# A change to a kernel

A Trainium2 kernel in raw Bass. Each change is traced through the code before it is run; then its result is given, and at the end why.

## The inputs

From the reference program:

~~~python
kernel_name = 'mk_gnn_ffn_d2_gnn_r8_d1d545'
~~~

The reference program's inputs, by name, type and shape:

~~~text
x: float32 [1024, 512]
src: int32 [17408]
dst: int32 [17408]
L0_gnn_Wq: float32 [512, 512]
L0_gnn_bq: float32 [512]
L0_gnn_Wk: float32 [512, 512]
L0_gnn_bk: float32 [512]
L0_gnn_Wv: float32 [512, 512]
L0_gnn_bv: float32 [512]
L0_ffn_gate_w: float32 [512, 8]
L0_ffn_gate_b: float32 [8]
L0_ffn_w1: float32 [8, 512, 256]
L0_ffn_b1: float32 [8, 256]
L0_ffn_w2: float32 [8, 256, 512]
L0_ffn_b2: float32 [8, 512]
L1_gnn_W1: float32 [512, 1024]
L1_gnn_b1: float32 [1024]
L1_gnn_W2: float32 [1024, 512]
L1_gnn_b2: float32 [512]
L1_gnn_eps: float32 [1]
L1_ffn_Wq: float32 [512, 512]
L1_ffn_bq: float32 [512]
L1_ffn_Wk: float32 [512, 512]
L1_ffn_bk: float32 [512]
L1_ffn_Wv: float32 [512, 512]
L1_ffn_bv: float32 [512]
L1_ffn_Wo: float32 [512, 512]
L1_ffn_bo: float32 [512]
L1_ffn_g1: float32 [512]
L1_ffn_beta1: float32 [512]
L1_ffn_g2: float32 [512]
L1_ffn_beta2: float32 [512]
L1_ffn_Wg: float32 [512, 8]
L1_ffn_bg: float32 [8]
L1_ffn_W1: float32 [8, 512, 256]
L1_ffn_b1: float32 [8, 256]
L1_ffn_W2: float32 [8, 256, 512]
L1_ffn_b2: float32 [8, 512]
~~~

## The kernel

This version passes the check below. Parts that the changes do not touch are left out, as marked.

~~~python
import concourse.bass as bass
from concourse import mybir
F32 = mybir.dt.float32
F32R = mybir.dt.float32r
F16 = mybir.dt.float16
I32 = mybir.dt.int32
U32 = mybir.dt.uint32
ALU = mybir.AluOpType
ACT = mybir.ActivationFunctionType
X_AXIS = mybir.AxisListType.X
Copy, Identity = ACT.Copy, ACT.Identity
P = 128
def ds(i, n=1):
    return bass.ds(i, n)
def build(nc, a, out, ctx):
    N, D = a["x"].shape
    NE = a["src"].shape[0]
    NT, KT = N // P, D // P
    HALF = N // 2
    EC = NE // P
    NEXP, _, HID = a["L0_ffn_w1"].shape
    HB = HID // P
# ... lines 23 to 29 stand in the diff
    def const(name, shape, dt):
        size = 2 if dt == F16 else 4
        for s in shape[1:]:
            size *= s
        t = nc.alloc_sbuf_tensor_at(name, shape, dt, offset=place[0])
        place[0] += (size + 31) // 32 * 32
        return t
    ident = const("ident", [P, P], F32)
    ident16 = const("ident16", [P, P], F16)
    ident1024 = const("ident1024", [P, P], F16)
    earlier = const("earlier", [P, P], F32)
    spare = const("spare", [P, 1], F32)
    index_s = const("index_s", [P, 2, 4], U32)
    count_s = const("count_s", [P, 2, 4], F32)
    stats = const("stats", [P, NT, 6], F32)
    mv = const("mv", [P, NT, 2], F32)
    ve, rstd, inv, sq = (const(n, [P, NT], F32) for n in ("ve", "rstd", "inv", "sq"))
    bq0 = const("bq0", [P, KT], F32)
    bk0 = const("bk0", [P, KT], F32)
    b1_0 = const("b1_0", [P, NEXP * HB], F32)
    gb1 = const("gb1", [P, GB], F32)
    bq1 = const("bq1", [P, KT], F32)
    bq1s = const("bq1s", [P, KT], F32)
    bk1 = const("bk1", [P, KT], F32)
    bv1 = const("bv1", [P, KT], F32)
# ... lines 55 to 62 stand in the diff
    row0 = const("row0", [P, D], F32)
    gates = const("gates", [P, NT, NEXP], F32)
# ... lines 65 to 71 stand in the diff
    RAW = const("RAW", [P, 4, D], F32)
    WH = const("WH", [P, 8, D], F32R)
    wl_offset = place[0]
    WL = const("WL", [P, 8, D], F32R)
    X = const("X", [P, NT, D], F32)
    A0 = place[0]
    K = 1024
    def f(t):
        return t.bitcast(F32)
    def arena(name, shape, dt, kb):
        return nc.alloc_sbuf_tensor_at(name, shape, dt, offset=A0 + int(kb * K))
    XTH = arena("XTH", [P, KT, N], F32R, 0)
    XTL = arena("XTL", [P, KT, N], F32R, 16)
    SR = arena("SR", [P, NT, N], F32, 0)
    QH = arena("QH", [P, KT, N], F32R, 32)
    QL = arena("QL", [P, KT, N], F32R, 48)
    KH = arena("KH", [P, KT, N], F32R, 64)
    KL = arena("KL", [P, KT, N], F32R, 80)
    VH = arena("VH", [P, NT, D], F32R, 96)
# ... lines 91 to 97 stand in the diff
    src_i = arena("src_i", [P, EC], I32, 120)
    dst_i = arena("dst_i", [P, EC], I32, 121)
    junk = arena("junk", [P, 2, 4, P], F32, 122)
# ... lines 101 to 105 left out
    index = arena("index", [P, EC], U32, 132)
# ... lines 107 to 109 left out
    HF = arena("HF", [P, HB, N], F32, 48)
    HH = arena("HH", [P, 2, HB, N], F32R, 56)
    HL = arena("HL", [P, 2, HB, N], F32R, 72)
    cmp4 = arena("cmp4", [P, 2, NT, NEXP, NEXP], F32, 88)
    XNH = arena("XNH", [P, NT, D], F32R, 48)
    XNL = arena("XNL", [P, NT, D], F32R, 64)
    CG = arena("CG", [P, 2, N], F32, 80)
    CGH = arena("CGH", [P, 2, N], F32R, 88)
    CGL = arena("CGL", [P, 2, N], F32R, 96)
# ... lines 119 to 127 stand in the diff
    AP_ = arena("AP_", [P, 4, N], F32, -16)
    CXH = WH[:, 4:6, :].rearrange("p a b -> p (a b)")
    CXL = WH[:, 6:8, :].rearrange("p a b -> p (a b)")
    VF = nc.alloc_sbuf_tensor_at("VF", [P, 2, HALF], F32, offset=wl_offset + 4 * D * 4)
# ... lines 132 to 134 left out
    PS = nc.alloc_psum_tensor("PS", [P, 8, 512], F32)
    def banks(b, n=2):
        return PS[:, b:b + n, :].rearrange("p a b -> p (a b)")
    tables = [nc.dram_tensor(f"edge_table{r}", (N * N + P, 1), F32, kind="Internal").ap() for r in range(TABLES)]
    counts_d = nc.dram_tensor("counts", (N, N), F32, kind="Internal").ap()
    x_d = nc.dram_tensor("x_saved", (P, NT * D), F32, kind="Internal").ap()
# ... lines 141 to 149 left out
    staged, scattered = sem("staged"), [sem(f"scattered{r}") for r in range(TABLES)]
    raw_in = [sem(f"raw_in{s}") for s in range(4)]
    w_hi, w_ready = sem("w_hi"), sem("w_ready")
    gw_hi, gw_ready = sem("gw_hi"), sem("gw_ready")
    def stage_semaphores(stage, names, **rings):
        one = {n: sem(f"{stage}_{n}") for n in names.split()}
        more = {n: [sem(f"{stage}_{n}{i}") for i in range(k)] for n, k in rings.items()}
        return {**one, **more}
# ... lines 158 to 167 stand in the diff
    wq = {0: a["L0_gnn_Wq"], 1: a["L1_ffn_Wq"]}
    wk = {0: a["L0_gnn_Wk"], 1: a["L1_ffn_Wk"]}
    def colblock(w, n):
        return w.rearrange("(k p) n -> p k n", p=P)[:, :, ds(n * P, P)]
# ... lines 172 to 179 left out
    def three_pass(pe, outs, lh, ll, rh, rl, first, last):
        for lhs, rhs, j in ((lh, rh, 0), (lh, rl, 1), (ll, rh, 2)):
            for o, r in zip(outs, rhs):
                got = pe.matmul(o, lhs, r, start=first and j == 0, stop=last and j == 2)
        return got
# ... lines 185 to 188 left out
    def _(sp):
        def wait(s, value):
            sp.wait_ge(s, value)
            if not isinstance(value, int):
                sp.nop(nofuse=True)
# ... lines 194 to 228 left out
        def moe_load(u0, w1, w2):
# ... lines 230 to 239 left out
            with sp.Fori(0, NEXP - 1) as m:
                load_w1(m + 1, u0 + 2 + 4 * m, 2)
                load_w2(m, u0 + 4 + 4 * m, 0)
            load_w2(NEXP - 1, u0 + 4 * NEXP - 2, 2)
# ... lines 244 to 250 stand in the diff
                             tables[r][ds(t * P * N, P * N), :].rearrange("(p f) o -> p (f o)", p=P)).then_inc(A["c_in"][par], 16)
        def count_out(t, par):
            sp.dma_start(counts_d[ds(t * P, P), :], CT[:, par, 0, :]).then_inc(A["stored"], 16)
# ... lines 254 to 256 left out
        with sp.Fori(0, NT // 2 - 1) as i:
            for par in range(2):
                wait(A["summed"], 2 * i + par + 1)
# ... lines 260 to 270 left out
        for par in range(2):
# ... lines 272 to 280 left out
        with sp.Fori(0, 2) as g:
# ... lines 282 to 286 left out
        sp.dma_start(row0[:, :], a["L1_ffn_bo"].partition_broadcast(P)).then_inc(row0c_in, 16)
        def att_load(hp, j):
            n = ("L1_ffn_Wk", "L1_ffn_Wq", "L1_ffn_Wv", "L1_ffn_Wo")[j]
            if j < 3:
# ... lines 291 to 302 stand in the diff
            wait(G["yfree"][b], 4)
# ... lines 304 to 316 stand in the diff
        for j, n in enumerate(("L1_ffn_g1", "L1_ffn_beta1", "L1_ffn_g2", "L1_ffn_beta2")):
            sp.dma_start(rows1[:, j, :], a[n].partition_broadcast(P)).then_inc(rows1_in, 16)
        moe_load(U_MOE1, a["L1_ffn_W1"], a["L1_ffn_W2"])
        for t in range(NT):
            wait(F["done"], t + 1)
            sp.dma_start(out[t * P:(t + 1) * P, :], X[:, t, :]).then_inc(F["out"], 16)
        wait(F["out"], 16 * NT)
    @block.gpsimd
    def _(gp):
        def wait(s, value):
            gp.wait_ge(s, value)
            if not isinstance(value, int):
                gp.nop(nofuse=True)
# ... lines 330 to 339 left out
        gp.affine_select(out=earlier[:, :], in_=earlier[:, :], compare_op=ALU.is_gt, fill=1.0,
                         base=0, pattern=[[-1, P]], channel_multiplier=1).then_inc(setup, 1)
        gp.affine_select(out=lower[:, :, :], in_=lower[:, :, :], compare_op=ALU.is_gt, fill=0.0,
                         base=0, pattern=[[1, NEXP], [-1, NEXP]], channel_multiplier=0).then_inc(setup, 1)
        gp.iota(spare[:, :], pattern=[[0, 1]], base=N * N, channel_multiplier=1,
                allow_small_or_imprecise_dtypes=True).then_inc(setup, 1)
        for r in range(TABLES):
            wait(tables_clear[r], 32)
        with gp.Fori(0, QUADS // 2) as i:
            for par in range(2):
                q = 2 * i + par
                wait(edges_ready, q + 1)
# ... lines 352 to 362 stand in the diff
                gp.tensor_scalar(RAW[:, raw, :], RAW[:, raw, :], DH ** -0.5, None, ALU.mult).then_inc(B["scaled"], 1)
                wait(B["scaled"], scaled + 1)
            wh = WH[:, slot, :] if wh is None else wh
            wl = WL[:, slot, :] if wl is None else wl
            gp.tensor_copy(wh, RAW[:, raw, :]).then_inc(w_hi, 1)
            wait(w_hi, u + 1)
            gp.tensor_tensor(wl, RAW[:, raw, :], f(wh), ALU.subtract).then_inc(w_ready, 1)
        wait(w_ready, U_FFN0)
        wait(Q0["ps"], 8)
        for b in range(HB):
            split(U_FFN0 + b, U_FFN0 // 4, b, b)
# ... lines 374 to 384 stand in the diff
            if not skip_first:
                for b in range(HB):
                    split(u0 + b, u0 // 4, b, b)
            def pair(half, par, last=False):
                m = 2 * half + par
                if not last:
                    wait(M["h_ps"], which * (HB * NEXP) + 2 * m)
                    for b in range(HB):
                        split(u0 + 2 + 4 * m + b, u0 // 4 + m, 2 + b, 2 * (1 - par) + b)
                wait(M["w2used"][par], which * (NEXP // 2) + half)
# ... lines 395 to 407 left out
        for par in range(2):
# ... lines 409 to 417 left out
        def att_split(hp, j):
            if j == 0:
                wait(B["k_ps"], 2 * hp)
            elif j == 1:
                wait(B["q_ps"], 2 * hp)
            elif j == 2:
                wait(B["v_ps"], 2 * hp)
            elif hp >= 2:
                wait(B["y_ps"], NT * (hp - 1))
            u = U_ATT + 4 * hp + j
            if j == 3:
                split(u, u // 4, j, j, wh=WO[hp % 2][0], wl=WO[hp % 2][1])
            else:
                split(u, u // 4, j, j, scaled=hp if j == 1 else None)
        def normalise(i):
            wait(B["rden"], i + 1)
            gp.tensor_scalar(AP_[:, i % 4, :], AP_[:, i % 4, :], rden[:, i % 4:i % 4 + 1], None,
                             ALU.mult).then_inc(B["norm"], 1)
        for j in range(4):
            att_split(0, j)
# ... lines 438 to 452 stand in the diff
    def _(act):
        def wait(s, value):
            act.wait_ge(s, value)
            if not isinstance(value, int):
                act.nop(nofuse=True)
        def copy(dst, src, s, **kw):
            act.activation(dst, src, Copy, **kw).then_inc(s, 1)
# ... lines 460 to 474 left out
        with act.Fori(0, 2) as i:
            for j in range(4):
                n = 2 * i + j // 2
                dst, bias = ((QH, bq0), (KH, bk0))[j % 2]
                wait(Q0["ps"], 4 * i + j + 1)
                act.activation(dst[:, ds(n), :].rearrange("p a n -> p (a n)"), banks(2 * (j % 2)), Identity,
                               bias=bias[:, ds(n)]).then_inc(Q0["hi"], 1)
# ... lines 482 to 507 left out
        p_hi(NT // 2 - 1, 1)
        def moe(turn, which):
# ... lines 510 to 516 stand in the diff
            def hidden(half, par):
                e = 2 * half + par
                for b in range(HB):
                    act.wait_ge(M["h_ps"], which * (HB * NEXP) + 2 * e + b + 1)
                    wait(M["hl"], which * (HB * NEXP) + 2 * e)
                    act.activation(HF[:, b, :], banks(2 * b), ACT.Gelu,
                                   bias=b1[:, ds(2 * e + b)]).then_inc(M["gelu"][b], 1)
                    act.wait_ge(M["gelu"][b], which * NEXP + e + 1)
# ... lines 525 to 532 stand in the diff
                hidden(i, 1)
                hidden(i + 1, 0)
# ... lines 535 to 538 left out
        for t in range(NT):
            act.wait_ge(LN["xn"], NT * 2 + t + 1)
            copy(XNH[:, t, :], XN[:, t, :], G["hi"])
# ... lines 542 to 549 left out
        with act.Fori(0, 2) as g:
            for n in range(4):
                act.wait_ge(G["h_ps"], 4 * g + n + 1)
                wait(G["ml"][n % 2], 2 * g + n // 2)
                act.activation(MF[:, n % 2, :], banks(2 * (n % 2)), ACT.Relu,
                               bias=gb1[:, ds(4 * g + n)]).then_inc(G["relu"][n % 2], 1)
                act.wait_ge(G["relu"][n % 2], 2 * g + n // 2 + 1)
                copy(MH[:, n, :], MF[:, n % 2, :], G["mh"])
        root(3)
        transposed(2)
        act.wait_ge(B["bq"], 3)
        def q_hi(hp, half, bank=7):
# ... lines 562 to 568 stand in the diff
            for h in range(2):
                r = slice(h * DH, (h + 1) * DH)
                act.activation(AK[r, hp % 2, h, half * HALF:(half + 1) * HALF], PS[r, bank, :], Identity,
                               bias=bk1[r, hp:hp + 1]).then_inc(B["k_hi"], 1)
        def v_copy(hp, half, bank=7):
            act.wait_ge(B["v_ps"], 2 * hp + half + 1)
            copy(VF[:, half, :], PS[:, bank, :], B["v_f"])
        def v_hi(hp, half, bank=7):
            act.wait_ge(B["vt_ps"], 2 * hp + half + 1)
            copy(AV[:, hp % 2, :, 4 * half:4 * half + 4, 0:DH],
                 PS[:, bank, :].rearrange("p (t h c) -> p h t c", t=4, h=2), B["v_hi"])
        def head_exp(i):
            act.wait_ge(B["mx"], i + 1)
            if i >= 4:
                act.wait_ge(B["t_ps"][1], i - 3)
            act.activation(AP_[:, i % 4, :], banks(2 * (i % 2)), ACT.Exp, bias=neg_max[:, i % 4:i % 4 + 1],
                           accum_out=denom[:, i % 4:i % 4 + 1]).then_inc(B["exp"], 1)
# ... lines 586 to 592 left out
        def context_hi(g):
            hp, c, h = g // 4, (g // 2) % 2, g % 2
            act.wait_ge(B["pv_ps"][1], g + 1)
            if hp:
                act.wait_ge(B["y_ps"], NT * (hp - 1) + 4 * c + 4)
            r = slice(h * DH, (h + 1) * DH)
            act.activation(CXH[r, c * HALF:(c + 1) * HALF], PS[0:DH, 6, :], Identity,
                           bias=BVA[0:DH, h, hp:hp + 1]).then_inc(B["cx_hi"], 1)
        for half in range(2):
            k_hi(0, half, 4 + half)
            q_hi(0, half, 6 + half)
        for half in range(2):
            v_copy(0, half, half)
        for half in range(2):
# ... lines 607 to 629 stand in the diff
        root(5)
    @block.vector
    def _(v):
        def lo(dst, src, hi, s):
            v.tensor_tensor(dst, src, f(hi), ALU.subtract).then_inc(s, 1)
        def lo_biased(dst, src, bias, hi, s):
            v.scalar_tensor_tensor(out=dst, in0=src, scalar=bias, in1=f(hi), op0=ALU.add, op1=ALU.subtract).then_inc(s, 1)
        def layernorm(turn, src, dst):
            done = [turn * (2 * NT + 5)]
# ... lines 639 to 725 left out
        v.tensor_tensor(X[:, :, :], X[:, :, :], row0[:, :].unsqueeze(1).to_broadcast([P, NT, D]), ALU.add).then_inc(Q0["bias"], 1)
# ... lines 727 to 767 left out
        v.wait_ge(A["done"][0], NT // 2)
        v.wait_ge(A["done"][1], NT // 2)
        def moe(turn, which, acc):
# ... lines 771 to 784 stand in the diff
            if which == 0:
                own(v.tensor_reduce(out=gsum[:, :], in_=gtmp[:, :, :], axis=X_AXIS, op=ALU.max))
                v.wait_ge(M["gate_dve"], steps[0])
                v.tensor_tensor(gtmp[:, :, :], gtmp[:, :, :], wide(gsum[:, :]), ALU.subtract).then_inc(M["shifted"], 1)
                v.wait_ge(M["g_exp"], 1)
                own(v.tensor_reduce(out=gsum[:, :], in_=gtmp[:, :, :], axis=X_AXIS, op=ALU.add))
                v.wait_ge(M["gate_dve"], steps[0])
                own(v.reciprocal(gsum[:, :], gsum[:, :]))
                v.wait_ge(M["gate_dve"], steps[0])
# ... lines 794 to 797 left out
            other = gtmp[:, :, :].unsqueeze(2).to_broadcast(shape)
# ... lines 799 to 877 left out
                v.tensor_tensor(X[:, t, :], X[:, t, :], PS[:, 4 + t % 4, :], ALU.add).then_inc(G["yfree"][t % 4], 1)
        for b in range(4):
            v.wait_ge(G["yfree"][b], 4)
        layernorm(3, X, XN)
        v.tensor_scalar(bq1s[:, :], bq1[:, :], DH ** -0.5, None, ALU.mult).then_inc(B["bq"], 1)
        for h in range(2):
            v.tensor_copy(BVA[0:DH, h, :], bv1[h * DH:(h + 1) * DH, :]).then_inc(B["bq"], 1)
        transposed(2)
        v.wait_ge(row0c_in, 16)
        v.tensor_tensor(XN[:, :, :], XN[:, :, :], row0[:, :].unsqueeze(1).to_broadcast([P, NT, D]), ALU.add).then_inc(B["bias"], 1)
        v.wait_ge(B["bias"], 1)
        v.wait_ge(B["bq"], 3)
# ... lines 890 to 904 stand in the diff
            lo(AV[:, hp % 2, :, t, DH:P], PS[:, bank, :].rearrange("p (t h c) -> p h t c", t=4, h=2),
               AV[:, hp % 2, :, t, 0:DH], B["v_lo"])
        def maximum(i):
            v.wait_ge(B["s_ps"], i + 1)
            v.tensor_reduce(out=neg_max[:, i % 4:i % 4 + 1], in_=banks(2 * (i % 2)), axis=X_AXIS, op=ALU.max,
                            negate=True).then_inc(B["mx"], 1)
        def denominator(i):
            v.wait_ge(B["exp"], i + 1)
            v.reciprocal(rden[:, i % 4:i % 4 + 1], denom[:, i % 4:i % 4 + 1]).then_inc(B["rden"], 1)
# ... lines 914 to 918 left out
        def context_lo(g):
# ... lines 920 to 922 left out
            lo_biased(CXL[r, q], PS[0:DH, 6, :], BVA[0:DH, h, hp:hp + 1], CXH[r, q], B["cx_lo"])
            v.wait_ge(B["cx_lo"], 2 * g + 1)
            v.tensor_tensor(CXL[r, q], PS[DH:P, 6, :], f(CXL[r, q]), ALU.add).then_inc(B["cx_lo"], 1)
        def output(hp, t, bank=7):
            v.wait_ge(B["y_ps"], NT * hp + t + 1)
            v.tensor_tensor(XN[:, t, :], XN[:, t, :], PS[:, bank, :], ALU.add).then_inc(B["yfree"], 1)
        for half in range(2):
            k_lo(0, half, 4 + half)
            q_lo(0, half, 6 + half)
# ... lines 932 to 958 stand in the diff
        for t in range(3, NT):
            output(KT - 1, t, 7 if t == 3 else t - 4)
        v.wait_ge(B["yfree"], NT * KT)
        def gain(g, b, g_done, b_done):
            for t in range(NT):
                v.tensor_tensor(XN[:, t, :], XN[:, t, :], rows1[:, g, :], ALU.mult).then_inc(g_done, 1)
            for t in range(NT):
                v.wait_ge(g_done, t + 1)
                v.tensor_tensor(XN[:, t, :], XN[:, t, :], rows1[:, b, :], ALU.add).then_inc(b_done, 1)
# ... lines 968 to 978 left out
            v.tensor_tensor(X[:, t, :], X[:, t, :], XN[:, t, :], ALU.add).then_inc(F["done"], 1)
    @block.tensor
    def _(pe):
        def transposes(turn, src, ready, before):
            for t in range(NT):
# ... lines 984 to 986 left out
                for k in range(KT):
                    got = pe.transpose(PS[:, t % 2, k * P:(k + 1) * P], src[:, t, k * P:(k + 1) * P], ident[:, :])
# ... lines 989 to 991 left out
        def columns(b, slot, th=XTH, tl=XTL):
            for k in range(KT):
                got = three_pass(pe, two_banks(b), wblk(WH, slot, k), wblk(WL, slot, k), halves(th, k), halves(tl, k),
# ... lines 995 to 1018 left out
        for par in range(2):
# ... lines 1020 to 1028 left out
        for par in range(2):
            pe.wait_ge(keyrow_used[par], QUADS // 2)
        for t in range(NT):
# ... lines 1032 to 1034 left out
            for k in range(KT):
                got = three_pass(pe, two_banks(4 + 2 * (t % 2)), QH[:, k, q], QL[:, k, q], halves(KH, k), halves(KL, k),
                                 k == 0, k == KT - 1)
            got.then_inc(Q0["s_ps"], 1)
        def p_transposes(half, par):
            pe.wait_ge(A["exp"], 2 * half + par + 1)
            pe.wait_ge(A["t_lo"][par], half)
            for k in range(NT):
                got = pe.transpose(banks(4 + 2 * par)[:, k * P:(k + 1) * P], PR[:, par, k * P:(k + 1) * P], ident[:, :])
            got.then_inc(A["t_ps"][par], 1)
        def values(half, par):
            pe.wait_ge(A["t_lo"][par], half + 1)
            pe.wait_ge(A["done"][par], half)
            for k in range(NT):
                got = three_pass(pe, [PS[:, par, :]], PTH[:, par, k * P:(k + 1) * P], PTL[:, par, k * P:(k + 1) * P],
# ... lines 1050 to 1061 left out
        values(NT // 2 - 1, 1)
        def moe(turn, which, ready, before, u0):
            transposes(turn, XN, ready, before)
# ... lines 1065 to 1076 stand in the diff
                    pe.wait_ge(w_ready, u0 + 1 + b if first else u0 + 4 * e - 1 + b)
                    pe.wait_ge(M["gelu"][b], which * NEXP + e)
                    columns(2 * b, 2 * par + b).then_inc(M["h_ps"], 1)
            def outputs(half, par, last=False):
                m = 2 * half + par
                pe.wait_ge(w_ready, u0 + 4 * NEXP if last else u0 + 4 * m + 6)
                pe.wait_ge(M["hl"], which * (HB * NEXP) + 2 * m + 2)
                for t in range(NT):
                    pe.wait_ge(M["yfree"][t % 4], which * (2 * NEXP) + 2 * m + t // 4)
                    for b in range(HB):
                        got = three_pass(pe, [PS[:, 4 + t % 4, :]], HH[:, par, b, t * P:(t + 1) * P],
                                         HL[:, par, b, t * P:(t + 1) * P], [WH[:, 4 + 2 * par + b, :]],
                                         [WL[:, 4 + 2 * par + b, :]], b == 0, b == HB - 1)
                    if t < NT - 1:
                        got.then_inc(M["y_ps"], 1)
                    else:
                        got.then_inc(M["w2used"][par], 1)
            hidden(0, 0, first=True)
            pe.wait_ge(M["gates"], which + 1)
# ... lines 1096 to 1106 stand in the diff
                hidden(i, 1)
                outputs(i, 0)
                hidden(i + 1, 0)
# ... lines 1110 to 1114 left out
        for b in range(4):
            pe.wait_ge(M["yfree"][b], 2 * NEXP)
        for t in range(NT):
# ... lines 1118 to 1121 left out
            for k in range(KT):
                got = three_pass(pe, two_banks(2 * k), XNH[:, t, k * P:(k + 1) * P], XNL[:, t, k * P:(k + 1) * P],
# ... lines 1124 to 1126 left out
        with pe.Fori(0, 2) as g:
# ... lines 1128 to 1134 left out
            for t in range(NT):
                pe.wait_ge(G["yfree"][t % 4], 2 * g + t // 4)
                for n in range(4):
                    got = three_pass(pe, [PS[:, 4 + t % 4, :]], MH[:, n, t * P:(t + 1) * P], ML[:, n, t * P:(t + 1) * P],
# ... lines 1139 to 1141 left out
        def project(slot, half, bank):
            q = slice(half * HALF, (half + 1) * HALF)
            for k in range(KT):
                got = three_pass(pe, [PS[:, bank, :]], wblk(WH, slot, k), wblk(WL, slot, k), [XTH[:, k, q]], [XTL[:, k, q]],
                                 k == 0, k == KT - 1)
            return got
        def project_k(hp, half, bank=7):
            pe.wait_ge(w_ready, U_ATT + 4 * hp + 1)
            project(0, half, bank).then_inc(B["k_ps"], 1)
        def project_q(hp, half, bank=7):
            pe.wait_ge(w_ready, U_ATT + 4 * hp + 2)
            project(1, half, bank).then_inc(B["q_ps"], 1)
        def project_v(hp, half, bank=7):
            pe.wait_ge(w_ready, U_ATT + 4 * hp + 3)
            project(2, half, bank).then_inc(B["v_ps"], 1)
        def transpose_v(hp, half, bank=7):
            pe.wait_ge(B["v_f"], 2 * hp + half + 1)
            for t in range(4):
                got = pe.transpose(PS[:, bank, t * P:(t + 1) * P], VF[:, half, t * P:(t + 1) * P], ident[:, :])
            got.then_inc(B["vt_ps"], 1)
        def head_scores(i):
            hp, m = i // (2 * NT), i % (2 * NT)
            h, t = (m // 4) % 2, 4 * (m // 8) + m % 4
# ... lines 1165 to 1179 stand in the diff
            for half in range(2):
                if i:
                    pe.wait_ge(B["t_lo"][half], i)
                for k in range(4):
                    c = 4 * half + k
                    got = pe.transpose(PS[:, 4 + half, k * P:(k + 1) * P], AP_[:, i % 4, c * P:(c + 1) * P], ident[:, :])
                got.then_inc(B["t_ps"][half], 1)
        def head_values(g, half):
# ... lines 1188 to 1194 left out
            for k in range(4 * half, 4 * half + 4):
                if k:
                    pe.matmul(PS[0:DH, 6, :], AV[:, hp % 2, h, k, 0:DH], APL[:, k, :], start=False, stop=False)
                got = pe.matmul(PS[:, 6, :], AV[:, hp % 2, h, k, :], APH[:, k, :], start=k == 0, stop=k == NT - 1)
                if not k:
                    got = pe.matmul(PS[0:DH, 6, :], AV[:, hp % 2, h, k, 0:DH], APL[:, k, :], start=False, stop=False)
            got.then_inc(B["pv_ps"][half], 1)
        def output(hp, t, bank=7):
            if t == 0:
                pe.wait_ge(w_ready, U_ATT + 4 * hp + 4)
            pe.wait_ge(B["cx_lo"], 8 * hp + 4 * (t // 4) + 4)
            q = slice(t * P, (t + 1) * P)
            three_pass(pe, [PS[:, bank, :]], CXH[:, q], CXL[:, q], [WO[hp % 2][0]], [WO[hp % 2][1]],
                       True, True).then_inc(B["y_ps"], 1)
        for half in range(2):
            pe.wait_ge(TR["done"], NT * 2 + 4 * half + 4)
            project_k(0, half, 4 + half)
            project_q(0, half, 6 + half)
        for half in range(2):
            project_v(0, half, half)
        for half in range(2):
            transpose_v(0, half, 2 + half)
# ... lines 1217 to 1279 stand in the diff
                bank7(hp, m)
                if m % 4 == 3:
                    head_values(i // 4, 0)
        head_values(4 * KT - 1, 1)
        pe.wait_ge(B["yfree"], NT * (KT - 1) + 3)
        for t in range(3, NT):
            output(KT - 1, t, 7 if t == 3 else t - 4)
        moe(3, 1, F["n1"], 0, U_MOE1)
_INS = ["x", "src", "dst"] + ["L0_gnn_" + n for n in ("Wq", "bq", "Wk", "bk", "Wv", "bv")] + \
# ... lines 1289 to 1308 left out
~~~

## The check

Each version is built for the chip and then run in the instruction-level simulator with its race detector on. The run must end, and the outputs must be finite and agree with the reference within bounds. A version can fail by a data race, a semaphore race, a deadlock, NaN or inf, wrong values, a read of memory that it has not written, or a refusal by the build. The simulator fills memory that was never written with NaN and refuses most reads of bytes that still belong to an earlier tile.

## Change 1, to the kernel above

~~~diff
--- before.py
+++ after.py
@@ -23,7 +23,7 @@
     GB = a["L1_gnn_W1"].shape[1] // P
     NH, DH = 8, D // 8
     NEG = 1000000.0
-    TABLES = 4
+    TABLES = 2
     QUADS = EC // 4
     assert EC % 4 == 0 and HB == 2 and GB == 8 and NT == 8 and KT == 4
     place = [((nc.sbuf_base + 31) // 32) * 32]
@@ -55,8 +55,7 @@
     BVA = const("BVA", [P, 2, KT], F32)
     b1_1 = const("b1_1", [P, NEXP * HB], F32)
     gw = const("gw", [P, 2, KT, NEXP], F32)
-    gwh = const("gwh", [P, 2, KT, NEXP], F32R)
-    gwl = const("gwl", [P, 2, KT, NEXP], F32R)
+    gws = const("gws", [P, 2, KT, 2 * NEXP], F32R)
     gbias = const("gbias", [P, 2, NEXP], F32)
     eps1 = const("eps1", [P, 2], F32)
     b2 = const("b2", [NEXP, 2, D], F32)
@@ -65,7 +64,7 @@
     gtmp = const("gtmp", [P, NT, NEXP], F32)
     gsum = const("gsum", [P, NT], F32)
     lower = const("lower", [P, NEXP, NEXP], F32)
-    gatesT = const("gatesT", [NEXP, N], F32)
+    gatesT = const("gatesT", [2 * NEXP, N], F32)
     neg_max = const("neg_max", [P, 4], F32)
     denom = const("denom", [P, 4], F32)
     rden = const("rden", [P, 4], F32)
@@ -91,7 +90,7 @@
     VL = arena("VL", [P, NT, D], F32R, 112)
     XN0 = arena("XN0", [P, NT, D], F32, 96)
     zeros = arena("zeros", [P, 2048], F32, 112)
-    CT = arena("CT", [P, 2, TABLES, N], F32, 32)
+    CT = arena("CT", [P, 2, 4, N], F32, 32)
     PR = arena("PR", [P, 2, N], F32, 64)
     PTH = arena("PTH", [P, 2, N], F32R, 72)
     PTL = arena("PTL", [P, 2, N], F32R, 80)
@@ -119,9 +118,9 @@
     MF = arena("MF", [P, 2, N], F32, 80)
     MH = arena("MH", [P, 4, N], F32R, 48)
     ML = arena("ML", [P, 4, N], F32R, 64)
-    AQ = arena("AQ", [P, 2, 2, N], F32R, 48)
+    AQH = arena("AQH", [P, 2, N], F32R, 48)
+    AQL = arena("AQL", [P, 2, N], F32R, 56)
     AK = arena("AK", [P, 2, 2, N], F32R, 64)
-    AKL = arena("AKL", [P, 2, N], F32R, 80)
     AV = arena("AV", [P, 2, 2, NT, P], F32R, 88)
     APH = arena("APH", [P, NT, HALF], F32R, 104)
     APL = arena("APL", [P, NT, HALF], F32R, 120)
@@ -158,10 +157,10 @@
     LN = stage_semaphores("norm", "dve var root xn")
     TR = stage_semaphores("xt", "ps hi done")
     Q0 = stage_semaphores("qkv0", "ps hi v_ps v_hi v_done s_ps s_done bias", lo=2)
-    A = stage_semaphores("att0", "sum1 summed penalty m1 m2 mx exp rden stored", c_in=2, t_ps=2, t_hi=2, t_lo=2, av_ps=2, done=2)
+    A = stage_semaphores("att0", "summed penalty m1 m2 mx exp rden stored", c_in=2, t_ps=2, t_hi=2, t_lo=2, av_ps=2, done=2)
     M = stage_semaphores("moe", "lg_ps gate_dve shifted g_exp gates gt_ps gt g_ps acc h_ps hh hl y_ps", w2used=2, gelu=2, yfree=4)
     G = stage_semaphores("gnn", "hi lo eps diag chi clo ps rt_hi rt_lo h_ps mh y_ps featsum", c_in=2, relu=2, ml=2, yfree=4)
-    B = stage_semaphores("att1", "bq scaled q_ps q_hi q_lo k_ps k_hi k_lo k_twice v_ps v_f vt_ps v_hi v_lo s_ps mx exp rden norm "
+    B = stage_semaphores("att1", "bq scaled q_ps q_hi q_lo k_ps k_hi k_lo q_twice v_ps v_f vt_ps v_hi v_lo s_ps mx exp rden norm "
                          "cx_hi cx_lo y_ps yfree bias x_saved x_back", t_ps=2, t_hi=2, t_lo=2, pv_ps=2)
     row0c_in = sem("row0c_in")
     F = stage_semaphores("fin", "g1 n1 g2 n2 done out")
@@ -244,7 +243,7 @@
         for b in range(HB):
             load(U_FFN0 + b, raw3(b), a["L0_ffn_w1"][0].rearrange("(k p) h -> p k h", p=P)[:, :, b * P:(b + 1) * P], b, None)
         for r in range(TABLES):
-            wait(scattered[r], 16 * QUADS)
+            wait(scattered[r], 32 * QUADS)
         def count_in(t, par):
             for r in range(TABLES):
                 sp.dma_start(CT[:, par, r, :],
@@ -291,12 +290,12 @@
                 load(U_ATT + 4 * hp + j, raw3(j), colblock(a[n], hp), j, None)
             else:
                 load(U_ATT + 4 * hp + j, RAW[:, j, :], a[n][hp * P:(hp + 1) * P, :], j, None)
-        def keys_twice(hp):
-            for half in range(2):
-                wait(B["k_hi"], 4 * hp + 2 * half + 2)
-                q = slice(half * HALF, (half + 1) * HALF)
-                sp.dma_start(f(AK[DH:P, hp % 2, 0, q]), f(AK[0:DH, hp % 2, 0, q])).then_inc(B["k_twice"], 16)
-                sp.dma_start(f(AK[0:DH, hp % 2, 1, q]), f(AK[DH:P, hp % 2, 1, q])).then_inc(B["k_twice"], 16)
+        def queries_twice(hp, half):
+            wait(B["q_lo"], 4 * hp + 2 * half + 2)
+            q = slice(half * HALF, (half + 1) * HALF)
+            for t in (AQH, AQL):
+                sp.dma_start(f(t[DH:P, 0, q]), f(t[0:DH, 0, q])).then_inc(B["q_twice"], 16)
+                sp.dma_start(f(t[0:DH, 1, q]), f(t[DH:P, 1, q])).then_inc(B["q_twice"], 16)
         for j in range(4):
             att_load(0, j)
         for b in range(4):
@@ -304,13 +303,15 @@
         sp.dma_start(x_d[:, :], X[:, :, :].rearrange("p t d -> p (t d)")).then_inc(B["x_saved"], 16)
         for j in range(3):
             att_load(1, j)
-        keys_twice(0)
+        queries_twice(0, 0)
+        queries_twice(0, 1)
         for hp in range(KT - 1):
             att_load(hp + 1, 3)
             if hp + 2 < KT:
                 for j in range(3):
                     att_load(hp + 2, j)
-            keys_twice(hp + 1)
+            queries_twice(hp + 1, 0)
+            queries_twice(hp + 1, 1)
         wait(B["t_ps"][1], 2 * NT * KT)
         sp.dma_start(X[:, :, :].rearrange("p t d -> p (t d)"), x_d[:, :]).then_inc(B["x_back"], 16)
         wait(B["y_ps"], NT * KT)
@@ -352,11 +353,12 @@
                 gp.tensor_copy(index_s[:, par, :], index[:, ds(4 * q, 4)]).then_inc(staged, 1)
                 gp.tensor_copy(count_s[:, par, :], count[:, ds(4 * q, 4)]).then_inc(staged, 1)
                 wait(staged, 2 * q + 2)
-                for r in range(TABLES):
-                    wait(scattered[r], 16 * q)
+                for c in range(4):
+                    r = c % TABLES
+                    wait(scattered[r], 32 * q + 16 * (c // TABLES))
                     gp.indirect_dma_start(
-                        out=tables[r], out_offset=bass.IndirectOffsetOnAxis(ap=index_s[:, par, r:r + 1], axis=0),
-                        in_=count_s[:, par, r:r + 1], in_offset=None, compute_op=ALU.add).then_inc(scattered[r], 16)
+                        out=tables[r], out_offset=bass.IndirectOffsetOnAxis(ap=index_s[:, par, c:c + 1], axis=0),
+                        in_=count_s[:, par, c:c + 1], in_offset=None, compute_op=ALU.add).then_inc(scattered[r], 16)
         def split(u, turn, raw, slot, scaled=None, wh=None, wl=None):
             wait(raw_in[raw], 16 * (turn + 1))
             if scaled is not None:
@@ -374,11 +376,8 @@
         with gp.Fori(0, NT // 2) as i:
             for par in range(2):
                 t = 2 * i + par
-                wait(A["c_in"][par], 64 * i + 64)
-                gp.tensor_tensor(CT[:, par, 0, :], CT[:, par, 0, :], CT[:, par, 1, :], ALU.add).then_inc(A["sum1"], 1)
-                gp.tensor_tensor(CT[:, par, 2, :], CT[:, par, 2, :], CT[:, par, 3, :], ALU.add).then_inc(A["sum1"], 1)
-                wait(A["sum1"], 2 * t + 2)
-                gp.tensor_tensor(CT[:, par, 0, :], CT[:, par, 0, :], CT[:, par, 2, :], ALU.add).then_inc(A["summed"], 1)
+                wait(A["c_in"][par], 32 * i + 32)
+                gp.tensor_tensor(CT[:, par, 0, :], CT[:, par, 0, :], CT[:, par, 1, :], ALU.add).then_inc(A["summed"], 1)
                 wait(A["summed"], t + 1)
                 gp.tensor_scalar(CT[:, par, 1, :], CT[:, par, 0, :], 1.0, NEG, ALU.min, ALU.mult).then_inc(A["penalty"], 1)
         def moe_split(which, u0, skip_first):
@@ -438,15 +437,16 @@
         for j in range(3):
             att_split(1, j)
         normalise(0)
+        normalise(1)
         for hp in range(KT):
             for m in range(2 * NT):
                 i = 2 * NT * hp + m
-                if i + 1 < 2 * NT * KT:
-                    normalise(i + 1)
+                if i + 2 < 2 * NT * KT:
+                    normalise(i + 2)
                 if m == 9 and hp + 1 < KT:
                     att_split(hp + 1, 3)
-                if m in (10, 12, 13) and hp + 2 < KT:
-                    att_split(hp + 2, (10, 12, 13).index(m))
+                if m in (10, 14, 15) and hp + 2 < KT:
+                    att_split(hp + 2, (10, 14, 15).index(m))
         wait(B["y_ps"], NT * KT)
         moe_split(1, U_MOE1, False)
     @block.scalar
@@ -510,7 +510,11 @@
             transposed(turn)
             if which == 0:
                 act.wait_ge(cols_in, 16 * 13)
-                copy(gwh[:, :, :, :], gw[:, :, :, :], gw_hi)
+                copy(gws[:, :, :, 0:NEXP], gw[:, :, :, :], gw_hi)
+            for half in range(2):
+                act.wait_ge(M["lg_ps"], 2 * which + half + 1)
+                copy(gatesT[:, half * HALF:(half + 1) * HALF], PS[0:2 * NEXP, 4 + half, :], M["gt"])
+            if which == 0:
                 act.wait_ge(M["shifted"], 1)
                 act.activation(gtmp[:, :, :], gtmp[:, :, :], ACT.Exp).then_inc(M["g_exp"], 1)
             b1 = (b1_0, b1_1)[which]
@@ -525,8 +529,8 @@
                     act.wait_ge(M["w2used"][par], which * (NEXP // 2) + half)
                     copy(HH[:, par, b, :], HF[:, b, :], M["hh"])
             def transposed_gates():
-                act.wait_ge(M["gt_ps"], which + 1)
-                copy(gatesT[:, :], PS[0:NEXP, 4:6, :].rearrange("p a b -> p (a b)"), M["gt"])
+                act.wait_ge(M["gt_ps"], 2 * which + 2)
+                copy(gatesT[0:NEXP, :], PS[0:NEXP, 4:6, :].rearrange("p a b -> p (a b)"), M["gt"])
             hidden(0, 0)
             transposed_gates()
             with act.Fori(0, NEXP // 2 - 1) as i:
@@ -562,7 +566,7 @@
             act.wait_ge(B["q_ps"], 2 * hp + half + 1)
             for h in range(2):
                 r = slice(h * DH, (h + 1) * DH)
-                act.activation(AQ[r, hp % 2, h, half * HALF:(half + 1) * HALF], PS[r, bank, :], Identity,
+                act.activation(AQH[r, h, half * HALF:(half + 1) * HALF], PS[r, bank, :], Identity,
                                bias=bq1s[r, hp:hp + 1]).then_inc(B["q_hi"], 1)
         def k_hi(hp, half, bank=7):
             act.wait_ge(B["k_ps"], 2 * hp + half + 1)
@@ -607,23 +611,24 @@
             v_hi(0, half, 2 + half)
         act.wait_ge(B["x_saved"], 16)
         head_exp(0)
+        head_exp(1)
         for hp in range(KT):
             for m in range(2 * NT):
                 i = 2 * NT * hp + m
-                if i + 1 < 2 * NT * KT:
-                    head_exp(i + 1)
+                if i + 2 < 2 * NT * KT:
+                    head_exp(i + 2)
                 head_hi(i)
                 if m % 4 == 0 and i:
                     context_hi(i // 4 - 1)
                 if hp + 1 < KT:
-                    if m in (2, 3):
-                        k_hi(hp + 1, m - 2)
-                    if m in (6, 7):
-                        q_hi(hp + 1, m - 6)
+                    if m in (1, 3):
+                        k_hi(hp + 1, m // 2)
+                    if m in (5, 13):
+                        q_hi(hp + 1, m // 8)
+                    if m in (7, 9):
+                        v_copy(hp + 1, m // 8)
                     if m in (10, 11):
-                        v_copy(hp + 1, m - 10)
-                    if m in (14, 15):
-                        v_hi(hp + 1, m - 14)
+                        v_hi(hp + 1, m - 10)
         context_hi(4 * KT - 1)
         root(4)
         moe(3, 1)
@@ -771,14 +776,17 @@
             transposed(turn)
             if which == 0:
                 v.wait_ge(gw_hi, 1)
-                lo(gwl[:, :, :, :], gw[:, :, :, :], gwh[:, :, :, :], gw_ready)
-            v.wait_ge(M["lg_ps"], which * NT + NT)
-            steps = [10 * which]
+                lo(gws[:, :, :, NEXP:2 * NEXP], gw[:, :, :, :], gws[:, :, :, 0:NEXP], gw_ready)
+            v.wait_ge(M["gt_ps"], 2 * which + 1)
+            steps = [11 * which]
             def own(ins):
                 ins.then_inc(M["gate_dve"], 1)
                 steps[0] += 1
-            own(v.tensor_tensor(gtmp[:, :, :], PS[:, 7, 0:NT * NEXP].rearrange("p (t e) -> p t e", t=NT),
+            lg = PS[:, 7, 0:NT * 2 * NEXP].rearrange("p (t j e) -> p t j e", t=NT, j=2)
+            own(v.tensor_tensor(gtmp[:, :, :], lg[:, :, 1, :],
                             gbias[:, which, :].unsqueeze(1).to_broadcast([P, NT, NEXP]), ALU.add))
+            v.wait_ge(M["gate_dve"], steps[0])
+            own(v.tensor_tensor(gtmp[:, :, :], lg[:, :, 0, :], gtmp[:, :, :], ALU.add))
             v.wait_ge(M["gate_dve"], steps[0])
             def wide(t):
                 return t.unsqueeze(2).to_broadcast([P, NT, NEXP])
@@ -890,15 +898,15 @@
         def q_lo(hp, half, bank=7):
             q = slice(half * HALF, (half + 1) * HALF)
             for h in range(2):
-                r, other = slice(h * DH, (h + 1) * DH), slice((1 - h) * DH, (2 - h) * DH)
+                r = slice(h * DH, (h + 1) * DH)
                 v.wait_ge(B["q_hi"], 4 * hp + 2 * half + h + 1)
-                lo_biased(AQ[other, hp % 2, h, q], PS[r, bank, :], bq1s[r, hp:hp + 1], AQ[r, hp % 2, h, q], B["q_lo"])
+                lo_biased(AQL[r, h, q], PS[r, bank, :], bq1s[r, hp:hp + 1], AQH[r, h, q], B["q_lo"])
         def k_lo(hp, half, bank=7):
             q = slice(half * HALF, (half + 1) * HALF)
             for h in range(2):
-                r = slice(h * DH, (h + 1) * DH)
+                r, other = slice(h * DH, (h + 1) * DH), slice((1 - h) * DH, (2 - h) * DH)
                 v.wait_ge(B["k_hi"], 4 * hp + 2 * half + h + 1)
-                lo_biased(AKL[r, hp % 2, q], PS[r, bank, :], bk1[r, hp:hp + 1], AK[r, hp % 2, h, q], B["k_lo"])
+                lo_biased(AK[other, hp % 2, h, q], PS[r, bank, :], bk1[r, hp:hp + 1], AK[r, hp % 2, h, q], B["k_lo"])
         def v_lo(hp, half, bank=7):
             v.wait_ge(B["v_hi"], 2 * hp + half + 1)
             t = slice(4 * half, 4 * half + 4)
@@ -932,27 +940,29 @@
         for half in range(2):
             v_lo(0, half, 2 + half)
         maximum(0)
+        maximum(1)
         denominator(0)
-        maximum(1)
+        maximum(2)
+        denominator(1)
         for hp in range(KT):
             for m in range(2 * NT):
                 i = 2 * NT * hp + m
+                if i + 3 < 2 * NT * KT:
+                    maximum(i + 3)
                 if i + 2 < 2 * NT * KT:
-                    maximum(i + 2)
-                if i + 1 < 2 * NT * KT:
-                    denominator(i + 1)
+                    denominator(i + 2)
                 head_lo(i)
-                if hp and m in (0, 1, 4, 5, 8):
-                    output(hp - 1, 3 + (0, 1, 4, 5, 8).index(m))
-                if m in (9, 12, 13):
-                    output(hp, (9, 12, 13).index(m))
+                if hp and m in (0, 2, 4, 6, 8):
+                    output(hp - 1, 3 + m // 2)
+                if m in (12, 14, 15):
+                    output(hp, (12, 14, 15).index(m))
                 if hp + 1 < KT:
-                    if m in (2, 3):
-                        k_lo(hp + 1, m - 2)
-                    if m in (6, 7):
-                        q_lo(hp + 1, m - 6)
-                    if m in (14, 15):
-                        v_lo(hp + 1, m - 14)
+                    if m in (1, 3):
+                        k_lo(hp + 1, m // 2)
+                    if m in (5, 13):
+                        q_lo(hp + 1, m // 8)
+                    if m in (10, 11):
+                        v_lo(hp + 1, m - 10)
                 if m % 4 == 0 and i:
                     context_lo(i // 4 - 1)
         context_lo(4 * KT - 1)
@@ -1065,12 +1075,22 @@
             pe.wait_ge(TR["done"], NT * (turn + 1))
             if which == 0:
                 pe.wait_ge(gw_ready, 1)
+            for half in range(2):
+                q = slice(half * HALF, (half + 1) * HALF)
+                o = PS[0:2 * NEXP, 4 + half, :]
+                for k in range(KT):
+                    both, hi = gws[:, which, k, :], gws[:, which, k, 0:NEXP]
+                    if k:
+                        pe.matmul(o[0:NEXP, :], hi, XTL[:, k, q], start=False, stop=False)
+                    got = pe.matmul(o, both, XTH[:, k, q], start=k == 0, stop=k == KT - 1)
+                    if not k:
+                        pe.matmul(o[0:NEXP, :], hi, XTL[:, k, q], start=False, stop=False)
+                got.then_inc(M["lg_ps"], 1)
             for t in range(NT):
-                q = slice(t * P, (t + 1) * P)
-                for k in range(KT):
-                    got = three_pass(pe, [PS[:, 7, t * NEXP:(t + 1) * NEXP]], XTH[:, k, q], XTL[:, k, q],
-                                     [gwh[:, which, k, :]], [gwl[:, which, k, :]], k == 0, k == KT - 1)
-                got.then_inc(M["lg_ps"], 1)
+                pe.wait_ge(M["gt"], 3 * which + t // 4 + 1)
+                got = pe.transpose(PS[:, 7, t * 2 * NEXP:(t + 1) * 2 * NEXP], gatesT[:, t * P:(t + 1) * P],
+                                   ident[0:2 * NEXP, 0:2 * NEXP])
+            got.then_inc(M["gt_ps"], 1)
             def hidden(half, par, first=False):
                 e = 2 * half + par
                 for b in range(HB):
@@ -1096,11 +1116,11 @@
             for t in range(NT):
                 got = pe.transpose(PS[0:NEXP, 4 + t // 4, (t % 4) * P:(t % 4 + 1) * P], gates[:, t, :], ident[:, :])
             got.then_inc(M["gt_ps"], 1)
-            pe.wait_ge(M["gt"], which + 1)
+            pe.wait_ge(M["gt"], 3 * which + 3)
             for t in range(NT):
                 if t >= 4:
                     pe.wait_ge(M["acc"], which * NT + t - 3)
-                pe.matmul(PS[:, 4 + t % 4, :], gatesT[:, t * P:(t + 1) * P], b2[:, which, :],
+                pe.matmul(PS[:, 4 + t % 4, :], gatesT[0:NEXP, t * P:(t + 1) * P], b2[:, which, :],
                           start=True, stop=True).then_inc(M["g_ps"], 1)
             pe.wait_ge(M["acc"], which * NT + NT)
             with pe.Fori(0, NEXP // 2 - 1) as i:
@@ -1165,15 +1185,14 @@
             if i >= 2:
                 pe.wait_ge(B["exp"], i - 1)
             if m == 0:
-                pe.wait_ge(B["q_lo"], 4 * hp + 4)
                 pe.wait_ge(B["k_lo"], 4 * hp + 4)
-                pe.wait_ge(B["k_twice"], 64 * hp + 64)
-            q, r = slice(t * P, (t + 1) * P), slice(h * DH, (h + 1) * DH)
-            cols = [slice(n * HALF, (n + 1) * HALF) for n in range(2)]
-            for n in range(2):
-                pe.matmul(PS[:, 2 * (i % 2) + n, :], AQ[:, hp % 2, h, q], AK[:, hp % 2, h, cols[n]], start=True, stop=False)
-            for n in range(2):
-                got = pe.matmul(PS[:, 2 * (i % 2) + n, :], AQ[r, hp % 2, h, q], AKL[r, hp % 2, cols[n]], start=False, stop=True)
+            if m % 8 == 0:
+                pe.wait_ge(B["q_twice"], 128 * hp + 64 * (m // 8) + 64)
+            q = slice(t * P, (t + 1) * P)
+            for lhs in (AQH, AQL):
+                for n in range(2):
+                    got = pe.matmul(PS[:, 2 * (i % 2) + n, :], lhs[:, h, q], AK[:, hp % 2, h, n * HALF:(n + 1) * HALF],
+                                    start=lhs is AQH, stop=lhs is AQL)
             got.then_inc(B["s_ps"], 1)
         def head_transposes(i):
             pe.wait_ge(B["norm"], i + 1)
@@ -1217,63 +1236,62 @@
         head_scores(0)
         pe.wait_ge(B["v_lo"], 2)
         head_scores(1)
+        head_scores(2)
         def bank7(hp, m):
-            if m in (0, 1, 4, 5, 8):
+            more, old = hp + 1 < KT, NT * (hp - 1)
+            if m in (0, 2, 4, 6, 8) and hp:
+                if m == 2 and more:
+                    pe.wait_ge(B["k_lo"], 4 * hp + 6)
+                elif m == 4 and more:
+                    pe.wait_ge(B["k_lo"], 4 * hp + 8)
+                elif m == 6 and more:
+                    pe.wait_ge(B["q_lo"], 4 * hp + 6)
+                elif m == 8 and more:
+                    pe.wait_ge(B["v_f"], 2 * hp + 3)
+                else:
+                    pe.wait_ge(B["yfree"], old + 3 + m // 2)
+                output(hp - 1, 3 + m // 2)
+            elif m in (12, 14, 15):
+                if m == 12 and more:
+                    pe.wait_ge(B["v_lo"], 2 * hp + 4)
+                elif m == 14 and more:
+                    pe.wait_ge(B["q_lo"], 4 * hp + 8)
+                else:
+                    pe.wait_ge(B["yfree"], NT * hp + (12, 14, 15).index(m))
+                output(hp, (12, 14, 15).index(m))
+            elif more and m in (1, 3):
                 if hp:
-                    t = 3 + (0, 1, 4, 5, 8).index(m)
-                    if m == 0:
-                        pe.wait_ge(B["v_lo"], 2 * hp + 2)
-                    elif m == 4 and hp + 1 < KT:
-                        pe.wait_ge(B["k_lo"], 4 * hp + 8)
-                    elif m == 8 and hp + 1 < KT:
-                        pe.wait_ge(B["q_lo"], 4 * hp + 8)
-                    else:
-                        pe.wait_ge(B["yfree"], NT * (hp - 1) + t)
-                    output(hp - 1, t)
-            elif m in (9, 12, 13):
-                t = (9, 12, 13).index(m)
-                if m == 9 and hp:
-                    pe.wait_ge(B["yfree"], NT * hp)
-                elif m == 9:
-                    pe.wait_ge(B["q_lo"], 8)
-                elif m == 12 and hp + 1 < KT:
+                    pe.wait_ge(B["yfree"], old + 4 + m // 2)
+                elif m == 3:
+                    pe.wait_ge(B["k_lo"], 6)
+                project_k(hp + 1, m // 2)
+            elif more and m in (5, 13):
+                if m == 13:
+                    pe.wait_ge(B["yfree"], NT * hp + 1)
+                elif hp:
+                    pe.wait_ge(B["yfree"], old + 6)
+                else:
+                    pe.wait_ge(B["k_lo"], 8)
+                project_q(hp + 1, m // 8)
+            elif more and m in (7, 9):
+                if hp:
+                    pe.wait_ge(B["yfree"], old + 7 + m // 8)
+                elif m == 7:
+                    pe.wait_ge(B["q_lo"], 6)
+                else:
+                    pe.wait_ge(B["v_f"], 3)
+                project_v(hp + 1, m // 8)
+            elif more and m in (10, 11):
+                if m == 10:
                     pe.wait_ge(B["v_f"], 2 * hp + 4)
                 else:
-                    pe.wait_ge(B["yfree"], NT * hp + t)
-                output(hp, t)
-            elif hp + 1 < KT:
-                half = m % 2
-                if m == 2 and hp:
-                    pe.wait_ge(B["yfree"], NT * (hp - 1) + 5)
-                if m == 3:
-                    pe.wait_ge(B["k_lo"], 4 * hp + 6)
-                if m == 6 and hp:
-                    pe.wait_ge(B["yfree"], NT * (hp - 1) + 7)
-                if m == 6 and not hp:
-                    pe.wait_ge(B["k_lo"], 8)
-                if m == 7:
-                    pe.wait_ge(B["q_lo"], 4 * hp + 6)
-                if m == 10:
-                    pe.wait_ge(B["yfree"], NT * hp + 1)
-                if m == 11:
-                    pe.wait_ge(B["v_f"], 2 * hp + 3)
-                if m == 14:
-                    pe.wait_ge(B["yfree"], NT * hp + 3)
-                if m == 15:
                     pe.wait_ge(B["v_lo"], 2 * hp + 3)
-                if m < 4:
-                    project_k(hp + 1, half)
-                elif m < 8:
-                    project_q(hp + 1, half)
-                elif m < 12:
-                    project_v(hp + 1, half)
-                else:
-                    transpose_v(hp + 1, half)
+                transpose_v(hp + 1, m - 10)
         for hp in range(KT):
             for m in range(2 * NT):
                 i = 2 * NT * hp + m
-                if i + 2 < 2 * NT * KT:
-                    head_scores(i + 2)
+                if i + 3 < 2 * NT * KT:
+                    head_scores(i + 3)
                 head_transposes(i)
                 if m % 4 == 0 and i:
                     head_values(i // 4 - 1, 1)
~~~

### Trace

1. Hunks in order.
- `TABLES` 4 to 2; `CT` keeps 4 slots; `scattered` waits become `32 * QUADS`; the scatter issues four DMAs over two tables; one add replaces three.
- `gwh`, `gwl` merge into `gws`; `gatesT` gets `2 * NEXP` partitions; logits go to banks 4 and 5, through `gatesT`, then by transpose to bank 7; `lg_ps`, `gt`, `gt_ps`, `gate_dve` counts change.
- `AQ`, `AKL` become single-buffered `AQH` (48 KiB), `AQL` (56 KiB); `keys_twice` becomes `queries_twice` on `q_twice`; `k_lo` writes `AK[other]`.
- Lookahead grows by one: `normalise(i + 2)`, `head_exp(i + 2)`, `maximum(i + 3)`, `denominator(i + 2)`, `head_scores(i + 3)`.
- The bank 7 schedule is reordered on PE, ACT and DVE; `att_split` moves to m = 10, 14, 15.

2. Tables. Each table takes two DMAs per quad, 32 counts. Quad q, table 0: c = 0 waits `32q`, c = 2 waits `32q + 16`, so one accumulate is in flight per table. `count_in` adds 2 × 16 = 32 per trip, matching `32 * i + 32`. The zeroing of tables is left out. The printed counts agree.

3. Gates. `lg_ps` rises 2 per `moe`; ACT waits 1, 2, then 3, 4. `gt` rises 3 per `moe`; PE waits 1, 2, 3, then 4, 5, 6. `gt_ps` rises 2; DVE waits 1, then 3; ACT waits 2, then 4. `got.then_inc(M["lg_ps"])` sits on the `both` matmul, which is last at k = 3. `steps` grows from 10 to 11 with one added `own`; the rest of that count is left out. Does the second write of `gatesT[0:NEXP]` overtake the transposes that read it? It waits `gt_ps` at `2 * which + 2`, raised by later PE transposes, and matmuls complete in program order on TensorE. Closed.

4. Layout and scores. `AQH` is 2 × 1024 × 4 = 8192 bytes, 48 to 56 KiB; `AQL` 56 to 64; `AK` starts at 64. With Q duplicated over both partition halves and `AK` holding hi on `r` and lo on `other`, the two passes give (qh + ql)(kh + kl). All 128 partitions of each operand are written: `q_hi`/`q_lo` plus DMA, `k_hi` plus `k_lo`.

5. Does single-buffered `AQH` get overwritten early? Half 0 serves m = 0..7, half 1 serves m = 8..15. `head_scores(16hp + 7)` is issued at trip m = 4, before `project_q(hp + 1, 0)` at m = 5; `head_scores(16hp + 15)` at trip m = 12, before m = 13. `q_hi` waits `q_ps`, so both writes follow the reads. At trip m = 13, `head_scores(16(hp+1))` needs `q_twice` ≥ 128(hp+1) + 64, fed by `q_lo` from m = 5. At trip m = 5 the need is the half from the earlier m = 13. No cycle there.

6. Can `q_twice` be met by the wrong increments? SP runs `queries_twice(0, 0)` after `q_lo` ≥ 2 and `queries_twice(0, 1)` after `q_lo` ≥ 4. Each issues four DMAs of 16. SP never waits on `q_twice`. In the prologue PE runs `project_q(0, 0)` and `project_q(0, 1)`, and DVE runs both `q_lo` halves, with no dependence on the first four DMAs. So eight DMAs can be in flight on one semaphore, total 128. `head_scores(0)` waits `128 * 0 + 64 * 0 + 64` = 64. The Trainium skill, DMA: Bandwidth & Descriptors, states that DMA completion is not FIFO per issuing engine, and that a partial count on a shared semaphore can be filled by a later DMA's early completions. Hence 64 can arrive from a mix of both halves while part of half 0 has not landed. The passing code waited `64 * hp + 64`, the full total of its four DMAs before any next group could start. The new wait is for half of an unordered total, a semaphore race at the first `head_scores`. Later groups are ordered: half 0 of hp + 1 follows `project_q` at m = 5, behind the wait for 128 in `head_scores(8)`; half 1 follows m = 13, behind the wait for 192 in `head_scores(16)`.

7. Score banks and slots. `head_scores(2)` waits `exp` ≥ 1 before reusing banks 0 and 1; `head_exp(0)` waits `mx` ≥ 1 and `x_saved`, both reachable. Scores 1 write banks 2, 3 after `v_lo` ≥ 2. In the loop, trip i: `head_scores(i + 3)` needs exp(i + 1), issued at ACT trip i − 1, which needs `t_ps[1]` ≥ i − 2, done at PE trip i − 3. DVE trip i opens with `maximum(i + 3)`, needing PE trip i's first call. `head_transposes(i)` needs `t_lo` ≥ i from DVE trip i − 1 and `norm` ≥ i + 1 from `denominator(i)` at DVE trip i − 2. No cycle. `maximum(i + 3)` rewrites the `neg_max` slot read by exp(i − 1); `s_ps` ≥ i + 4 follows `exp` ≥ i + 2, which covers it. `denominator(i + 2)` rewrites the `rden` slot read by normalise(i − 2); `head_lo(i - 1)`, whose waits are left out, follows those transposes.

8. Bank 7 chain, hp = 1: m0 waits `yfree` 3 (outputs t = 0..2 of hp 0); m1 `yfree` 4; m2 `k_lo` 10; m3 `yfree` 5; m4 `k_lo` 12; m5 `yfree` 6; m6 `q_lo` 10; m7 `yfree` 7; m8 `v_f` 5; m9 `yfree` 8; m10 `v_f` 6; m11 `v_lo` 5; m12 `v_lo` 6; m13 `yfree` 9; m14 `q_lo` 12; m15 `yfree` 10. Each names the previous reader of the bank. For hp = 0: m3 `k_lo` 6, m5 `k_lo` 8, m7 `q_lo` 6, m9 `v_f` 3. For m1 at hp = 0, `v_lo` ≥ 2 follows the prologue `q_lo` on DVE's in-order queue. For hp = 3 the `yfree` values 19..23, 24..26 match. The chain holds.

9. Weight splits. `att_split(hp + 2, 1)` at GpSimd trip 14 waits `q_ps` ≥ 2hp + 4, raised at PE trip 13, which needs only `norm` through i, issued earlier. Slot 2 at trip 15 waits `v_ps` from PE trip 9. Split order keeps `w_ready` in sequence: (hp + 1, 3), then (hp + 2, 0..2). On SP, loads for hp + 2 precede `queries_twice(hp + 1, 0)`; the waits inside `load` are left out, and the same order held for `keys_twice`, with `q_lo` from m = 5 arriving without those loads being consumed.

10. `AV` buffer: `v_hi(hp + 1)` at m = 10 writes the parity last read by `head_values(4hp - 1, 1)` at PE trip m = 0, earlier than `transpose_v`. Ordered.

11. Weighing. Counts, banks and arithmetic close on the printed lines. The one open fault is step 6: the wait for 64 on `q_twice` with 128 unordered increments possible, met at the first `head_scores`. Its consequence could be reported as an unordered read of `AQH`, but the wait comes first. The forecast is a semaphore race.

Verdict before the run: it fails with a semaphore race (chance of passing: 17 in 100).

### Result

The version failed with a semaphore race.

~~~text
SemaphoreRace: PE (I-7818) waits for semaphore $218 att1_q_twice >= 64, which can be met by SP (I-465) (incremented it to 16), SP (I-466) (incremented it to 32), SP (I-467) (incremented it to 48), SP (I-468) (incremented it to 64) and also by SP (I-470) (incremented it to 80), SP (I-471) (incremented it to 96), SP (I-472) (incremented it to 112), SP (I-473) (incremented it to 128): on hardware the wait may pass after either.
~~~

## Trying a fix

Step 6 found it: `q_twice` is semaphore $218; I-465 to I-468 are the four copies of `queries_twice(0, 0)`, and I-470 to I-473 those of `queries_twice(0, 1)`. PE's wait for 64 can count either group. A repair must count each half alone; a semaphore per half does so without serialising the copies.

~~~diff
--- before.py
+++ after.py
@@ -161,6 +161,6 @@
     M = stage_semaphores("moe", "lg_ps gate_dve shifted g_exp gates gt_ps gt g_ps acc h_ps hh hl y_ps", w2used=2, gelu=2, yfree=4)
     G = stage_semaphores("gnn", "hi lo eps diag chi clo ps rt_hi rt_lo h_ps mh y_ps featsum", c_in=2, relu=2, ml=2, yfree=4)
-    B = stage_semaphores("att1", "bq scaled q_ps q_hi q_lo k_ps k_hi k_lo q_twice v_ps v_f vt_ps v_hi v_lo s_ps mx exp rden norm "
-                         "cx_hi cx_lo y_ps yfree bias x_saved x_back", t_ps=2, t_hi=2, t_lo=2, pv_ps=2)
+    B = stage_semaphores("att1", "bq scaled q_ps q_hi q_lo k_ps k_hi k_lo v_ps v_f vt_ps v_hi v_lo s_ps mx exp rden norm "
+                         "cx_hi cx_lo y_ps yfree bias x_saved x_back", t_ps=2, t_hi=2, t_lo=2, pv_ps=2, q_twice=2)
     row0c_in = sem("row0c_in")
     F = stage_semaphores("fin", "g1 n1 g2 n2 done out")
@@ -295,6 +295,6 @@
             q = slice(half * HALF, (half + 1) * HALF)
             for t in (AQH, AQL):
-                sp.dma_start(f(t[DH:P, 0, q]), f(t[0:DH, 0, q])).then_inc(B["q_twice"], 16)
-                sp.dma_start(f(t[0:DH, 1, q]), f(t[DH:P, 1, q])).then_inc(B["q_twice"], 16)
+                sp.dma_start(f(t[DH:P, 0, q]), f(t[0:DH, 0, q])).then_inc(B["q_twice"][half], 16)
+                sp.dma_start(f(t[0:DH, 1, q]), f(t[DH:P, 1, q])).then_inc(B["q_twice"][half], 16)
         for j in range(4):
             att_load(0, j)
@@ -1188,5 +1188,5 @@
                 pe.wait_ge(B["k_lo"], 4 * hp + 4)
             if m % 8 == 0:
-                pe.wait_ge(B["q_twice"], 128 * hp + 64 * (m // 8) + 64)
+                pe.wait_ge(B["q_twice"][m // 8], 64 * hp + 64)
             q = slice(t * P, (t + 1) * P)
             for lhs in (AQH, AQL):
~~~

Each wait now needs all four copies of its own half. The next group on that semaphore starts only after `project_q` for the next `hp`, which PE issues behind the wait, so its increments are ordered after it. One semaphore is added, while the change dropped `sum1` and two `scattered` ones. The early stop may have hidden a later fault, in the bank 7 order, the gate path or left-out lines; the printed counts make a pass likely. Chance of passing: 84 in 100.

The patched version passed the check.

The pass confirms the count per half, on the simulator only, since the patched version was not run on a chip. It cures the fault: each wait asks for all that its own semaphore can hold by then, with no extra order among the copies. It gives up nothing of the change except one more semaphore. A count per half is not the only repair, as the word "must" before the run had it: a wait for 128 at `head_scores(0)` would count all eight copies, at the price of waiting for both halves (not run). The fear of a later fault behind the early stop did not come true in this run.

## Why change 1 failed

The rule comes from the Trainium skill, DMA: Bandwidth & Descriptors: completion is not FIFO per issuing engine, and a later DMA's early completions can fill a shared count. On a chip PE could read half 0 of `AQH` or `AQL` before the copies land (not run). Before the change, the next group on `k_twice` depended on `project_k`, which PE issued after its wait.

The trace in hindsight. Step 6 decided it, by the right cause; its counts 64, 128 and 192 recompute. One false phrase, in step 9: PE trip 13 "needs only `norm` through i". `project_q` also waits `w_ready` ≥ `U_ATT + 4 * hp + 6` from GpSimd for head pair hp + 1, and the trip's `head_scores` waits `q_twice` from SP. Steps 2, 3, 7 and 9 rested on left-out lines: table zeroing, the `gate_dve` count, `head_lo`, `load`. The patched version keeps all of these unchanged and passed, which settles them for the simulator only.

To carry over. When a wait asks for part of the total that its semaphore can reach, check, prologue included, whether the increments that it does not count are ordered after the wait or after the increments that it counts. If they are ordered after neither, give each group its own semaphore, order the groups, or wait for the total of all that can be in flight.
